# A GPS graph layer: graph attention, linear attention and ternary feed-forward

A Trainium2 kernel in raw Bass, and a series of changes to it. Each change is traced through the code, then its result is given.

The kernel normalises 625 rows of `x` in `NT` = 5 tiles of 125 partitions and transposes them for f32r projections split into a high and a low part. Meanwhile the vector engine builds one-hot rows from the edges and the tensor engine multiplies them into edge counts. The arena offsets fix `D` = 1024, `ET` = 80, `SEG` = 16 and `RING` = 8. Graph attention, linear attention and a ternary feed-forward follow, with sums held in PSUM. Each engine runs its own block, and counting semaphores such as `ln_a` (ten increments a row), `oh_ready`, `oh_used`, `row_t` and `bank_free` order them.

## The inputs

The reference program's inputs, by name, type and shape:

~~~text
x: float32 [625, 1024]
src: int32 [10000]
dst: int32 [10000]
L0_gnn_W: float32 [4, 1024, 256]
L0_gnn_a_l: float32 [4, 256]
L0_gnn_a_r: float32 [4, 256]
L0_mix_w_qkv: float32 [1024, 3072]
L0_mix_w_o: float32 [1024, 1024]
L0_ffn_weight: float32 [1024, 1024]
L0_ffn_bias: float32 [1024]
~~~

## The kernel

This version passes the check below. Parts that the changes do not touch are left out, as marked.

~~~python
import concourse.bass as bass
from concourse import mybir
from contextlib import ExitStack
def gps_layer(nc, x, edges, a_lr, weights, ffn_weights, bias, out):
    f32, f32r, bf16 = mybir.dt.float32, mybir.dt.float32r, mybir.dt.bfloat16
    f16, i16, i32, fp8 = mybir.dt.float16, mybir.dt.int16, mybir.dt.int32, mybir.dt.float8e4
    ALU, ACT = mybir.AluOpType, mybir.ActivationFunctionType
    AX = mybir.AxisListType
    ds = bass.ds
    N, D = x.shape
    P = 125
    NT = N // P
    KT = D // 128
    HEADS, F = 4, 256
    CH = 512
    DK, PAIR = 64, 128
    NPAIR = D // PAIR
    HP = NPAIR // 2
    E = edges.shape[1]
    ET = E // P
    SEG = ET // NT
    RING = SEG // 2
    STATS_AT = [0, 1, 2, 3, 5, 6, 6, 7, 7]
    QUAD = 4
    HALF = (N + 1) // 2 + 1
    NPAD = 2 * ((N + 1) // 2)
    BASE = 4096
    GROUP_SEGS = [(0, 1), (2, 3), (4,)]
    NG = len(GROUP_SEGS)
    assert max(len(g) for g in GROUP_SEGS) * SEG * P < BASE and NT * P == N and ET * P == E
    MAGIC = 12582912.0
    NEG = -1.0e38
    NEG_FLOOR = -4.0e37
    SLOPE, LN_EPS, DEN_EPS = 0.2, 1e-5, 1e-6
    Z_CH, KV_CH, Q_CH = 2, 4, 2
    RQ = (Z_CH + KV_CH) * KT
    UPS = 2 * NT
    NU = D // CH * KT
    ctx = ExitStack()
    with ctx:
        base = (nc.sbuf_base + 31) // 32 * 32
        AREA = 60480
        RAW, WHI, WLO = 126016, 134208, 142400
        KVO, CNT, MSK, ELB, GAT = 150592, 154752, 161024, 167296, 172320
        PHI, TERN, TMP, FRAW, IOTA, END = 174752, 184992, 193184, 203424, 207520, 208800
        ctx.enter_context(nc.sbuf_tensor("arena", [128, END], mybir.dt.uint8))
        def at(name, shape, dtype, offset):
            return nc.alloc_sbuf_tensor_at(name, shape, dtype, offset=base + offset)
        def sb(name, shape, dtype=f32):
            return ctx.enter_context(nc.sbuf_tensor(name, shape, dtype))
        x_sb = at("x_sb", [P, NT, D], f32, 0)
        act_hi = at("act_hi", [128, KT, N], f32r, 20480)
        act_lo = at("act_lo", [128, KT, N], f32r, 40480)
        z_hi = at("z_hi", [P, NT, D], f32r, AREA)
        z_lo = at("z_lo", [P, NT, D], f32r, AREA + 20480)
        k_sb = at("k_sb", [P, NT, CH], f32, AREA + 40960)
        v_sb = at("v_sb", [P, NT, HP, PAIR + 1], f32, AREA + 51200)
        onehot_dst = at("onehot_dst", [P, RING, NPAD], bf16, AREA)
        onehot_src = at("onehot_src", [P, RING, HALF], bf16, AREA + 20032)
        csum = at("csum", [P, NT, HALF], f32, AREA + 32768)
        row_t_sb = at("row_t_sb", [128, 2, 4, P], f32, AREA + 40960)
        alr = at("alr", [P, 2, D], f32, AREA + 48512)
        edge_i = at("edge_i", [P, 2, ET], i32, AREA + 56704)
        half_i = at("half_i", [P, 2, ET], i32, AREA + 57344)
        dst_f = at("dst_f", [P, ET], f32, AREA + 57984)
        src_half = at("src_half", [P, ET], f32, AREA + 58304)
        src_worth = at("src_worth", [P, ET], f32, AREA + 58624)
        wo_hi = at("wo_hi", [128, KT, D], f32r, AREA)
        wo_lo = at("wo_lo", [128, KT, D], f32r, AREA + 32768)
        w_raw = at("w_raw", [128, QUAD, CH], f32, RAW)
        w_hi = at("w_hi", [128, QUAD, CH], f32r, WHI)
        w_lo = at("w_lo", [128, QUAD, CH], f32r, WLO)
        tern = at("tern", [128, KT, D], fp8, TERN)
        kv_blocks = at("kv_blocks", [128, NPAIR, PAIR + 2], f32, KVO)
        counts = at("counts", [P, NT, NPAD], i16, CNT)
        no_edge = at("no_edge", [P, NT, NPAD], bf16, MSK)
        el_rows = at("el_rows", [P, 2, N], f32, ELB)
        q_t = at("q_t", [128, NPAIR, N], f32, CNT)
        packed = at("packed", [P, NG, NT, HALF], f32, GAT)
        score = at("score", [P, 2, N], f32, GAT)
        exp_a = at("exp_a", [P, N], f32, GAT + 5024)
        exp_b = at("exp_b", [P, N], f32, GAT + 7552)
        prob = at("prob", [P, 2, N], f32, GAT + 10080)
        pt_hi = at("pt_hi", [P, NT, P], f32r, GAT + 15104)
        pt_lo = at("pt_lo", [P, NT, P], f32r, GAT + 17632)
        diag = at("diag", [P, 2, NT, P], f32, GAT + 10080)
# ... lines 87 to 93 left out
        tmp = at("tmp", [P, NT, CH], f32, TMP)
        unpack = at("unpack", [P, NT, HALF], f32, TMP)
        rows = at("rows", [P, 2, D], f32, TMP)
        iota = at("iota", [P, NPAD], f16, IOTA)
        ident = sb("ident", [128, 128])
        ones = sb("ones", [128, 128])
# ... lines 100 to 109 left out
        gmax = sb("gmax", [1, 1])
        abs_sum = sb("abs_sum", [128, NU + 1])
        scales = sb("scales", [128, 8])
        ps = ctx.enter_context(nc.psum_tensor("ps", [128, 8, 512], f32))
        pt_ps = ps[:, 5:7, :].rearrange("p b (c q) -> p (b c) q", q=128)
        AGG = 7
        def sem(name):
            return ctx.enter_context(nc.semaphore(name))
        edges_in, alr_in, bias_in = sem("edges_in"), sem("alr_in"), sem("bias_in")
        row_t_in = sem("row_t_in")
        x_in = [sem(f"x_in{t}") for t in range(NT)]
        raw_in = [sem(f"raw_in{s}") for s in range(QUAD)]
        f_in = [sem(f"f_in{s}") for s in range(2)]
        consts = sem("consts")
# ... lines 124 to 127 left out
        bank_free = sem("bank_free")
        ln_a, ln_std = sem("ln_a"), sem("ln_std")
        row_mid, row_ready, row_t = sem("row_mid"), sem("row_ready"), sem("row_t")
        act_ready = sem("act_ready")
# ... lines 132 to 151 left out
        wo_done, x1, centred_in = sem("wo_done"), sem("x1"), sem("centred_in")
        gm, gm_ps = sem("gm"), sem("gm_ps")
        quant, quant_ps, quant_ready = sem("quant"), sem("quant_ps"), sem("quant_ready")
        biased, ffn_done, y_ready, stored = sem("biased"), sem("ffn_done"), sem("y_ready"), sem("stored")
        X1S = 14
        LNS = 10
        ELS = 4
        EL0 = 1 + Z_CH * NT * ELS
        QT_STEP = 2 * KT - NT
        TERN_FIRST = 6
        NUNIT = HEADS * NT
        UNIT_STEPS = [5, 6, 7, 9, 10, 11, 12, 13, 14, 15]
        EL_STEP = 3
        def unit(u):
            return u // NT, u % NT
        def stream_q(i):
            return RQ + i if i < QUAD else RQ + QUAD + 2 * (i - QUAD) + 1
        def stream_o(i):
            return RQ + QUAD + 2 * i if i < NU - QUAD else RQ + NU + i
        NSTREAM = RQ + 2 * NU
        EARLY = RQ + QUAD
        block = ctx.enter_context(nc.Block())
        @block.sync
        def _(sp):
            sp.dma_start(edge_i[:], edges.rearrange("a (p t) -> p a t", p=P)).then_inc(edges_in, 16)
            for t in range(NT):
                sp.dma_start(x_sb[:, t, :], x[t * P:(t + 1) * P, :]).then_inc(x_in[t], 16)
            for s in range(QUAD):
                sp.dma_start(w_raw[:, s, :], weights[s]).then_inc(raw_in[s], 16)
            sp.dma_start(alr[:], bass.AP(a_lr.tensor, 0, [[0, P], [1, 2 * D]])).then_inc(alr_in, 16)
            def load_quad(q):
                for s in range(QUAD):
                    sp.wait_ge(w_ready, q * QUAD + (s + 1 - QUAD))
                    sp.dma_start(w_raw[:, s, :], weights[ds(q * QUAD + s, 1)].rearrange("a p n -> p (a n)"))\
                      .then_inc(raw_in[s], 16)
            for s in range(2):
                sp.dma_start(f_raw[:, s, :], ffn_weights[s]).then_inc(f_in[s], 16)
            with sp.Fori(1, NU // 2) as h:
                for s in range(2):
                    sp.wait_ge(f_abs, h * 2 + (s - 1))
                    sp.dma_start(f_raw[:, s, :], ffn_weights[ds(h * 2 + s, 1)].rearrange("a p n -> p (a n)"))\
                      .then_inc(f_in[s], 16)
            for s in range(2):
                sp.wait_ge(f_abs, NU + s - 1)
                sp.dma_start(f_raw[:, s, :], ffn_weights[s]).then_inc(f_in[s], 16)
            QA = EARLY // QUAD + 1
            with sp.Fori(1, QA) as q:
                load_quad(q)
            with sp.Fori(QA, NSTREAM // QUAD) as q:
                load_quad(q)
                for s in range(2):
                    u = (q - QA) * 2 + (s + 2)
                    sp.wait_ge(f_tern, u - 1)
                    sp.dma_start(f_raw[:, s, :], ffn_weights[ds(u, 1)].rearrange("a p n -> p (a n)"))\
                      .then_inc(f_in[s], 16)
            for u in range(2 + 2 * (NSTREAM // QUAD - QA), NU):
                sp.wait_ge(f_tern, u - 1)
                sp.dma_start(f_raw[:, u % 2, :], ffn_weights[u]).then_inc(f_in[u % 2], 16)
            sp.wait_ge(qt_done, 2 * NT)
            sp.dma_start(bias_sb[:], bass.AP(bias.tensor, 0, [[0, P], [1, D]])).then_inc(bias_in, 16)
            for t in range(NT):
                for c in range(2):
                    sp.wait_ge(y_ready, 2 * t + c + 1)
                    sp.dma_start(out[t * P:(t + 1) * P, c * CH:(c + 1) * CH],
                                 x_sb[:, t, c * CH:(c + 1) * CH]).then_inc(stored, 16)
            sp.wait_ge(stored, 16 * 2 * NT)
        @block.gpsimd
        def _(pool):
            pool.iota(iota[:], [[1, NPAD]], base=0, channel_multiplier=0,
                      allow_small_or_imprecise_dtypes=True).then_inc(consts, 1)
            pool.memset(zeros[:], 0.0).then_inc(consts, 1)
# ... lines 223 to 228 left out
            def lo_quad(q):
                for s in range(QUAD):
                    pool.wait_ge(w_hi_ready, q * QUAD + (s + 1))
                    pool.tensor_tensor(w_lo[:, s, :], w_raw[:, s, :], w_hi[:, s, :].bitcast(f32),
                                       ALU.subtract).then_inc(w_ready, 1)
            lo_quad(0)
            for t in range(NT):
                for b in range(2):
                    pool.wait_ge(row_t_in, 2 * t + b + 1)
                    sl = (slice(None), slice(4 * b, 4 * b + 4), slice(t * P, (t + 1) * P))
                    pool.tensor_tensor(act_lo[sl], row_t_sb[:, b, :, :], act_hi[sl].bitcast(f32),
                                       ALU.subtract).then_inc(act_ready, 1)
            with pool.Fori(1, EARLY // QUAD) as q:
                lo_quad(q)
            def lo_q(i):
                pool.wait_ge(w_hi_ready, stream_q(i) + 1)
                pool.tensor_tensor(w_lo[:, i % QUAD, :], w_raw[:, stream_q(i) % QUAD, :],
                                   w_hi[:, i % QUAD, :].bitcast(f32), ALU.subtract).then_inc(w_ready, 1)
            def lo_o(i):
                c, k = i // KT, i % KT
                pool.wait_ge(w_hi_ready, stream_o(i) + 1)
                pool.tensor_tensor(wo_lo[:, k, c * CH:(c + 1) * CH], w_raw[:, stream_o(i) % QUAD, :],
                                   wo_hi[:, k, c * CH:(c + 1) * CH].bitcast(f32),
                                   ALU.subtract).then_inc(w_ready, 1)
            for i in range(NU):
                lo_o(i)
                if i + QUAD < NU:
                    lo_q(i + QUAD)
            pool.wait_ge(bias_in, 16)
            for t in range(NT):
                pool.wait_ge(centred_in, t + 1)
                pool.tensor_tensor(x_sb[:, t, :], x_sb[:, t, :], bias_sb[:], ALU.add).then_inc(biased, 1)
        @block.scalar
        def _(act):
            def hi_unit(slot):
                act.activation(w_hi[:, slot, :], w_raw[:, slot, :], ACT.Copy).then_inc(w_hi_ready, 1)
            def row(t):
                act.wait_ge(ln_a, LNS * t + 5)
                act.activation(ln[:, t, 1:2], ln[:, t, 0:1], ACT.Sqrt).then_inc(ln_std, 1)
                if t >= 2:
                    act.wait_ge(row_t, 2 * (t - 1))
                act.activation(rows[:, t % 2, :], x_sb[:, t, :], ACT.Identity, bias=ln[:, t, 7:8]).then_inc(row_mid, 1)
                act.wait_ge(row_mid, t + 1)
                act.wait_ge(ln_a, LNS * (t + 1))
                act.activation(rows[:, t % 2, :], rows[:, t % 2, :], ACT.Identity, scale=ln[:, t, 6:7])\
                   .then_inc(row_ready, 1)
            def split_rows(t):
                for b in range(2):
                    src = pt_ps[:, 4 * b:4 * b + 4, :P]
                    act.wait_ge(row_t, 2 * t + b + 1)
                    act.activation(act_hi[:, 4 * b:4 * b + 4, t * P:(t + 1) * P], src, ACT.Copy)
                    if t >= 1:
                        act.wait_ge(act_ready, 2 * (t - 1) + b + 1)
                    act.activation(row_t_sb[:, b, :, :], src, ACT.Copy).then_inc(row_t_in, 1)
            def copy_counts(g):
                for nt in range(NT):
                    act.wait_ge(count_done, g * NT + nt + 1)
                    act.activation(packed[:, g, nt, :], ps[:P, nt, :HALF], ACT.Copy).then_inc(bank_free, 1)
            def abs_of(pair):
                for u in (2 * pair, 2 * pair + 1):
                    act.wait_ge(f_in[u % 2], 16 * (u // 2 + 1))
                    act.activation(f_raw[:, u % 2, :], f_raw[:, u % 2, :], ACT.Abs,
                                   accum_out=abs_sum[:, u:u + 1]).then_inc(f_abs, 1)
            row(0)
            for s in range(QUAD):
                act.wait_ge(raw_in[s], 16)
                hi_unit(s)
            row(1)
            abs_of(0)
            for t in range(NT):
                split_rows(t)
                if t + 2 < NT:
                    abs_of(t * 2 + 1)
                    row(t + 2)
                    abs_of(t * 2 + 2)
                elif t + 2 == NT:
                    abs_of(NU // 2 - 1)
                if t in (0, 2):
                    copy_counts(t // 2)
            copy_counts(2)
            def step_split(ci, k, q):
                s = k % QUAD
                act.wait_ge(raw_in[s], q * 16 + 16)
                if k < KT - 1:
                    act.wait_ge(w_used, ci * (KT - 1) + (k + 1))
                else:
                    act.wait_ge(proj_done, ci * NT + NT)
                hi_unit(s)
            with act.Fori(0, Z_CH) as c:
                for k in range(KT - 1):
                    step_split(c, k, c * 2 + (k // QUAD + 1))
                for nt in range(NT):
                    act.wait_ge(proj_done, c * NT + (nt + 1))
                    act.wait_ge(z_used, c * NT + (nt + 1))
                    act.activation(tmp[:, nt, :], ps[:P, nt, :], ACT.Copy).then_inc(bank_free, 1)
                step_split(c, KT - 1, c * 2 + 2)
                for nt in range(NT):
                    act.wait_ge(bank_free, (c + NG) * NT + (nt + 1))
                    act.activation(z_hi[:, nt, ds(c * CH, CH)], tmp[:, nt, :], ACT.Copy).then_inc(z_hi_ready, 1)
            def phi(dst, ci, round_, between=None):
                def exp(nt):
                    act.wait_ge(kq_min, round_ * NT + (nt + 1))
                    act.activation(dst[:, nt, :], dst[:, nt, :], ACT.Exp).then_inc(kq_exp, 1)
                for nt in range(NT):
                    act.wait_ge(proj_done, ci * NT + (nt + 1))
                    act.wait_ge(kq_ready, round_ * NT + (nt + 1))
# ... lines 335 to 340 left out
            def exps_of(u, un):
                b = u % 2
                act.wait_ge(st, un * 6 + 6)
                act.wait_ge(pr, un * 2 + 1)
                act.activation(exp_a[:], score[:, b, :], ACT.Exp, bias=sm[:, u, 2:3]).then_inc(exps, 1)
                act.activation(exp_b[:], score[:, b, :], ACT.Exp, bias=sm[:, u, 3:4], scale=SLOPE).then_inc(exps, 1)
            with act.Fori(0, 2) as j:
                for g in range(2 * KT):
                    if g == EL_STEP + 1:
# ... lines 350 to 354 left out
                    if g in UNIT_STEPS:
                        u = UNIT_STEPS.index(g)
                        act.wait_ge(pt_done, j * UPS + (u + 1))
                        act.wait_ge(agg_done, j * UPS + (u + 1))
# ... lines 359 to 361 left out
                    def split():
                        ci = j * 2 + (Z_CH + g // KT)
                        step_split(ci, g % KT, ci * 2 + (g % KT // QUAD + 1))
                    if g == KT - 1:
                        phi(k_sb, j * 2 + Z_CH, j, split)
                    elif g == 2 * KT - 1:
                        for nt in range(NT):
                            act.wait_ge(proj_done, (j * 2 + (Z_CH + 1)) * NT + (nt + 1))
# ... lines 370 to 374 left out
                        split()
                    else:
                        split()
            def hi_at(dst, pos):
                act.wait_ge(raw_in[pos % QUAD], 16 * (pos // QUAD + 1))
                act.activation(dst, w_raw[:, pos % QUAD, :], ACT.Copy).then_inc(w_hi_ready, 1)
            def hi_q(i):
                ci, k = Z_CH + KV_CH + i // KT, i % KT
                if i + QUAD < NU:
                    if k < KT - 1:
                        act.wait_ge(w_used, ci * (KT - 1) + k + 1)
                    else:
                        act.wait_ge(proj_done, ci * NT + NT)
                    hi_at(w_hi[:, i % QUAD, :], stream_q(i + QUAD))
            def copy_q_t(i):
                c, t = i // NT, i % NT
                act.wait_ge(qt_done, i + 1)
                act.activation(q_t[:, HP * c:HP * c + HP, t * P:(t + 1) * P],
                               pt_ps[:, 4 * (i % 2):4 * (i % 2) + 4, :P], ACT.Copy).then_inc(qt_free, 1)
            act.wait_ge(agg_done, NUNIT + 1)
            act.wait_ge(kv_done, 2 * 2 + 1)
            for i in range(NU):
                ci = Z_CH + KV_CH + i // KT
                hi_at(wo_hi[:, i % KT, i // KT * CH:(i // KT + 1) * CH], stream_o(i))
                if i % KT == KT - 1:
                    phi(phi_q, ci, 2 + i // KT, lambda: hi_q(i))
                else:
                    hi_q(i)
                if i >= QT_STEP:
# ... lines 404 to 406 left out
            def second_ln(t):
                act.wait_ge(x1, X1S * t + 7)
                act.activation(centred[:, t, :], x_sb[:, t, :], ACT.Identity, bias=ln[:, t, 7:8]).then_inc(centred_in, 1)
                act.activation(ln[:, t, 1:2], ln[:, t, 0:1], ACT.Sqrt).then_inc(ln_std, 1)
# ... lines 411 to 428 left out
        def _(dve):
            def rstd_step(i, c, signal, n):
                if i > 0:
                    dve.wait_ge(signal, n + i)
                if i == 0:
                    dve.reciprocal(c[:, 2:3], c[:, 1:2]).then_inc(signal, 1)
                elif i == 1:
                    dve.tensor_tensor(c[:, 3:4], c[:, 2:3], c[:, 2:3], ALU.mult).then_inc(signal, 1)
                elif i == 2:
                    dve.tensor_tensor(c[:, 4:5], c[:, 3:4], c[:, 0:1], ALU.mult).then_inc(signal, 1)
                elif i == 3:
                    dve.tensor_scalar(c[:, 5:6], c[:, 4:5], -0.5, 1.5, ALU.mult, ALU.add).then_inc(signal, 1)
                else:
                    dve.tensor_tensor(c[:, 6:7], c[:, 5:6], c[:, 2:3], ALU.mult).then_inc(signal, 1)
            dve.wait_ge(edges_in, 16)
            dve.tensor_copy(dst_f[:], edge_i[:, 1, :]).then_inc(idx, 1)
            dve.tensor_scalar(half_i[:, 0, :], edge_i[:, 0, :], 1, None, ALU.arith_shift_right).then_inc(idx, 1)
            dve.tensor_scalar(half_i[:, 1, :], edge_i[:, 0, :], 1, None, ALU.bitwise_and).then_inc(idx, 1)
            dve.wait_ge(idx, 3)
            dve.tensor_copy(src_half[:], half_i[:, 0, :]).then_inc(idx, 1)
            dve.tensor_scalar(src_worth[:], half_i[:, 1, :], float(BASE - 1), 1.0, ALU.mult, ALU.add).then_inc(idx, 1)
            dve.wait_ge(idx, 5)
            dve.wait_ge(consts, 5)
            def onehots(n, s):
                dve.wait_ge(oh_used, n * SEG + (s + 1))
                dve.tensor_scalar(onehot_dst[:, s % RING, :], iota[:], dst_f[:, ds(n * SEG + s, 1)], None,
                                  ALU.is_equal).then_inc(oh_ready, 1)
                dve.tensor_scalar(onehot_src[:, s % RING, :], iota[:, :HALF], src_half[:, ds(n * SEG + s, 1)],
                                  src_worth[:, ds(n * SEG + s, 1)], ALU.is_equal, ALU.mult).then_inc(oh_ready, 1)
            def statistics(n, step):
                row = x_sb[:, ds(n, 1), :].rearrange("p a d -> p (a d)")
                c = ln[:, ds(n, 1), :].rearrange("p a d -> p (a d)")
                if step < 2:
                    if step == 0:
                        for a in ([n] if isinstance(n, int) else range(2, NT)):
                            dve.wait_ge(x_in[a], 16)
                    dve.bn_stats(bn[:, step, :], row[:, step * CH:(step + 1) * CH]).then_inc(ln_a, 1)
                elif step == 2:
                    dve.bn_aggr(mv[:], bn[:].rearrange("p a b -> p (a b)")).then_inc(ln_a, 1)
                elif step == 3:
                    dve.wait_ge(ln_a, n * LNS + 3)
                    dve.tensor_scalar(c[:, 0:1], mv[:, 1:2], LN_EPS, None, ALU.add).then_inc(ln_a, 1)
                    dve.tensor_scalar(c[:, 7:8], mv[:, 0:1], -1.0, None, ALU.mult).then_inc(ln_a, 1)
                else:
                    if step == 4:
                        dve.wait_ge(ln_std, n + 1)
                    rstd_step(step - 4, c, ln_a, n * LNS + 5)
            def segment(n, rows_at):
                for s in range(SEG):
                    steps = [(t, i) for t, first in rows_at for i, at_ in enumerate(STATS_AT) if first + at_ == s]
                    for t, step in steps:
                        if step == 2:
                            dve.wait_ge(ln_a, t * LNS + 2)
                    onehots(n, s)
                    for t, step in steps:
                        statistics(t, step)
            segment(0, [(0, 0), (1, 8)])
            with dve.Fori(1, NT - 1) as n:
                segment(n, [(n + 1, 2)])
            segment(NT - 1, [])
            dve.wait_ge(f_abs, NU)
            dve.reduce_sum(abs_sum[:, NU:NU + 1], abs_sum[:, :NU], axis=AX.X).then_inc(fscale, 1)
            dve.wait_ge(row_t, 2 * NT)
            ups = 0
            dve.wait_ge(bank_free, NG * NT)
            for g in range(NG):
                pk, un, cs = packed[:, g, :, :], unpack[:], csum[:]
                dve.tensor_scalar(un, pk, -BASE / 2.0 + 48.0, 1.0 / BASE, ALU.add, ALU.mult).then_inc(up, 1)
                ups += 1
                dve.wait_ge(up, ups)
                dve.tensor_scalar(un, un, MAGIC, MAGIC, ALU.add, ALU.subtract).then_inc(up, 1)
                ups += 1
                dve.wait_ge(up, ups)
                dve.scalar_tensor_tensor(pk, un, -float(BASE), pk, ALU.mult, ALU.add).then_inc(up, 1)
                if g == 0:
                    dve.tensor_copy(cs, un).then_inc(up, 1)
                elif g < NG - 1:
                    dve.tensor_tensor(cs, cs, un, ALU.add).then_inc(up, 1)
                else:
                    dve.tensor_tensor(counts[:, :, 1:NPAD:2], cs[:, :, :NPAD // 2], un[:, :, :NPAD // 2],
                                      ALU.add).then_inc(up, 1)
                ups += 2
                dve.wait_ge(up, ups)
            for g in range(1, NG - 1):
                dve.tensor_tensor(packed[:, 0, :, :], packed[:, 0, :, :], packed[:, g, :, :], ALU.add).then_inc(up, 1)
                ups += 1
                dve.wait_ge(up, ups)
            dve.tensor_tensor(counts[:, :, 0:NPAD:2], packed[:, 0, :, :NPAD // 2],
                              packed[:, NG - 1, :, :NPAD // 2], ALU.add).then_inc(up, 1)
            ups += 1
            dve.wait_ge(up, ups)
# ... lines 520 to 524 left out
            dve.sem_inc(el, 1)
            with dve.Fori(0, Z_CH) as c:
                for nt in range(NT):
                    for a in range(2):
# ... lines 529 to 550 left out
            def phi(dst, round_, ci):
                def end(nt):
                    dve.wait_ge(kq_exp, round_ * NT + (nt + 1))
                    dve.scalar_tensor_tensor(dst[:, nt, :], tmp[:, nt, :], 1.0, dst[:, nt, :],
                                             ALU.add, ALU.max).then_inc(kq_ready, 1)
                for nt in range(NT):
                    dve.wait_ge(bank_free, (ci + NG) * NT + (nt + 1))
                    dve.tensor_scalar(dst[:, nt, :], tmp[:, nt, :], 0.0, None, ALU.min).then_inc(kq_min, 1)
                    if nt >= 1:
                        end(nt - 1)
                end(NT - 1)
# ... lines 562 to 580 left out
            def probs(u, j):
                a, dt = unit(u)
                un = j * UPS + u
                dve.wait_ge(exps, un * 2 + 2)
                dve.tensor_tensor(exp_a[:], exp_a[:], exp_b[:], ALU.max).then_inc(pr, 1)
                dve.wait_ge(pr, un * 2 + 2)
                dve.tensor_tensor_reduce(out=prob[:, u % 2, :], in0=exp_a[:], in1=counts[:, dt, :N], scale=1.0,
                                         scalar=0.0, op0=ALU.mult, op1=ALU.add,
                                         accum_out=ssum[:, u:u + 1]).then_inc(pr, 1)
            def take(u, j):
                un = j * UPS + u
                dve.wait_ge(pt_hi_ready, un + 1)
                dve.tensor_tensor(pt_lo[:], pt_ps[:P, 0:NT, :P], pt_hi[:].bitcast(f32),
                                  ALU.subtract).then_inc(pt_ready, 1)
            def add_gat(u, j):
                a, dt = unit(u)
                un = j * UPS + u
                dve.tensor_scalar(rsum[:, u:u + 1], ssum[:, u:u + 1], 1e-30, None, ALU.max).then_inc(rs, 1)
                dve.wait_ge(rs, un * 2 + 1)
                dve.reciprocal(rsum[:, u:u + 1], rsum[:, u:u + 1]).then_inc(rs, 1)
                dve.wait_ge(rs, un * 2 + 2)
                dve.wait_ge(agg_done, un + 2)
                cols = ds(j * 2 * F + a * F, F)
                dve.scalar_tensor_tensor(x_sb[:, dt, cols], ps[:P, AGG, :F], rsum[:, u:u + 1],
                                         x_sb[:, dt, cols], ALU.mult, ALU.add).then_inc(agg_free, 1)
            with dve.Fori(0, 2) as j:
                for a in range(2):
                    for s in range(NT):
# ... lines 609 to 634 left out
            def ternary(u):
                b, c, k = u % 2, u // KT, u % KT
                dve.wait_ge(f_in[b], 16 * ((NU + u) // 2 + 1))
                if u >= 2:
                    dve.wait_ge(f_tern, u - 1)
                dve.tensor_scalar(above[:, b, :], f_raw[:, b, :], scales[:, 1:2], None, ALU.is_gt,
                                  saturate=False).then_inc(f_above, 1)
                dve.wait_ge(f_above, u + 1)
                dve.scalar_tensor_tensor(tern[:, k, c * CH:(c + 1) * CH], f_raw[:, b, :], scales[:, 2:3],
                                         above[:, b, :], ALU.is_lt, ALU.subtract,
                                         saturate=False).then_inc(f_tern, 1)
            for u in range(TERN_FIRST):
                ternary(u)
            phi(phi_q, 2, Z_CH + KV_CH)
            for u in range(TERN_FIRST, NU):
                ternary(u)
            phi(phi_q, 3, Z_CH + KV_CH + 1)
            PB = [3, 3, 2]
            def attention(t):
                for b, n in enumerate(PB):
                    dve.wait_ge(num_done, 3 * t + b + 1)
                    src = ps[:P, 5 + b, :n * (PAIR + 2)].rearrange("p (r f) -> p r f", f=PAIR + 2)
# ... lines 657 to 661 left out
                if t >= 2:
                    dve.wait_ge(attn_t, 2 * (t - 1))
                for b, n in enumerate(PB):
                    for h in range(2):
                        src = ps[:P, 5 + b, :n * (PAIR + 2)].rearrange("p (r f) -> p r f", f=PAIR + 2)
# ... lines 667 to 670 left out
            def attn_split(t):
                for b in range(2):
                    dve.wait_ge(attn_hi, 2 * t + b + 1)
                    sl = (slice(None), slice(4 * b, 4 * b + 4), slice(t * P, (t + 1) * P))
                    dve.tensor_tensor(act_lo[sl], ps[:, 4 + b, :].rearrange("p (c q) -> p c q", q=128)[:, :, :P],
                                      act_hi[sl].bitcast(f32), ALU.subtract).then_inc(attn_lo, 1)
# ... lines 677 to 719 left out
            def quantise(t):
                dve.tensor_scalar(rows[:, t % 2, :], centred[:, t, :], ln[:, t, 5:6], 127.0,
                                  ALU.mult, ALU.min).then_inc(quant, 1)
                dve.wait_ge(quant, 3 + 2 * t + 1)
                dve.tensor_scalar(rows[:, t % 2, :], rows[:, t % 2, :], -128.0, MAGIC, ALU.max, ALU.add).then_inc(quant, 1)
            def finish(t):
                dve.wait_ge(biased, t + 1)
                for c in range(2):
                    dve.wait_ge(ffn_done, 2 * t + c + 1)
                    dve.scalar_tensor_tensor(x_sb[:, t, c * CH:(c + 1) * CH], ps[:P, 2 * (t % 2) + c, :],
                                             scales[:P, 5:6], x_sb[:, t, c * CH:(c + 1) * CH],
                                             ALU.mult, ALU.add).then_inc(y_ready, 1)
# ... lines 732 to 739 left out
        def _(pe):
            def three_pass(dst, a, b, first, last):
                pe.matmul(dst, a[0], b[0], start=first, stop=False)
                pe.matmul(dst, a[0], b[1], start=False, stop=False)
                return pe.matmul(dst, a[1], b[0], start=False, stop=last)
            def row_transposes(n):
                pe.wait_ge(row_ready, n + 1)
                for b in range(2):
                    if n > 0:
                        pe.wait_ge(row_t_in, 2 * (n - 1) + b + 1)
                    for c in range(4):
                        last = pe.transpose(pt_ps[:, 4 * b + c, :P],
                                            rows[:, n % 2, (4 * b + c) * 128:(4 * b + c + 1) * 128], ident[:P, :P])
                    last.then_inc(row_t, 1)
            def count(half, end):
                with pe.Fori(half, end) as q:
                    for s in range(RING):
                        pe.wait_ge(oh_ready, q * (2 * RING) + (2 * s + 2))
                        for nt in range(NT):
                            last = pe.matmul(ps[:P, nt, :HALF], onehot_dst[:, s, nt * P:(nt + 1) * P],
                                             onehot_src[:, s, :], start=False, stop=False)
                        last.then_inc(oh_used, 1)
            pe.sem_inc(oh_used, RING)
            pe.wait_ge(consts, 5)
            for g, segs in enumerate(GROUP_SEGS):
                for nt in range(NT):
                    if g > 0:
                        pe.wait_ge(bank_free, (g - 1) * NT + nt + 1)
                    pe.matmul(ps[:P, nt, :HALF], zeros[:], iota[:, :HALF], start=True, stop=False)
                for n in segs:
                    if n >= 1:
                        row_transposes(n - 1)
                    if n < NT - 1:
                        count(2 * n, 2 * n + 2)
                    else:
                        count(2 * n, 2 * n + 1)
                        row_transposes(n)
                        count(2 * n + 1, 2 * n + 2)
                    if n == segs[-1]:
                        for nt in range(NT):
                            pe.matmul(ps[:P, nt, :HALF], zeros[:], iota[:, :HALF], start=False,
                                      stop=True).then_inc(count_done, 1)
            pe.wait_ge(act_ready, 2 * NT)
            def step(ci, k, unit_no, slot):
                pe.wait_ge(w_ready, unit_no)
                for nt in range(NT):
                    if k == 0:
                        pe.wait_ge(bank_free, (ci + NG - 1) * NT + (nt + 1))
                    rws = slice(nt * P, (nt + 1) * P)
                    last = three_pass(ps[:P, nt, :], (act_hi[:, k, rws], act_lo[:, k, rws]),
                                      (w_hi[:, slot, :], w_lo[:, slot, :]), k == 0, k == KT - 1)
                    if k == KT - 1:
                        last.then_inc(proj_done, 1)
                if k < KT - 1:
                    last.then_inc(w_used, 1)
            with pe.Fori(0, Z_CH) as c:
                for k in range(KT):
                    step(c, k, c * KT + (k + 1), k % QUAD)
            pe.wait_ge(fscale, 1)
            pe.matmul(ps[:, 7, 0:1], ones[:], abs_sum[:, NU:NU + 1], start=True, stop=True).then_inc(fs_ps, 1)
            pe.sem_inc(kv_done, 1)
            pe.sem_inc(agg_done, 1)
            pe.sem_inc(agg_free, 1)
            pe.sem_inc(kv_free, 1)
            with pe.Fori(0, 2) as j:
                for g in range(2 * KT):
                    u = UNIT_STEPS.index(g) if g in UNIT_STEPS else None
                    if u is not None:
                        a, dt = unit(u)
# ... lines 809 to 813 left out
                    ci = j * 2 + (Z_CH + g // KT)
                    step(ci, g % KT, ci * KT + (g % KT + 1), g % QUAD)
                    if g == EL_STEP:
                        for a in range(2):
                            pe.wait_ge(el, j * (2 * NT) + (EL0 + a * NT + NT))
                            if a == 1:
                                pe.wait_ge(el_free, j * 2 + 1)
                            else:
                                pe.wait_ge(kv_free, j * 8 + 1)
                            for s in range(NT):
# ... lines 824 to 843 left out
            def q_transposes(i):
                pe.wait_ge(kq_ready, 3 * NT + i + 1)
                if i >= 2:
                    pe.wait_ge(qt_free, i - 1)
                for r in range(HP):
                    last = pe.transpose(pt_ps[:, 4 * (i % 2) + r, :P], phi_q[:, i % NT, r * 128:(r + 1) * 128],
                                        ident[:P, :P])
                last.then_inc(qt_done, 1)
            for i in range(NU):
                if i == QT_STEP:
                    pe.wait_ge(kv_free, 2 * 8 + 1)
                if i >= QT_STEP:
                    q_transposes(i - QT_STEP)
                step(Z_CH + KV_CH + i // KT, i % KT, stream_q(i) + 1, i % QUAD)
            for i in range(NT, 2 * NT):
                q_transposes(i)
            def numerator(t):
                for r in range(NPAIR):
                    b, i = r // 3, r % 3
                    last = pe.matmul(ps[:P, 5 + b, i * (PAIR + 2):(i + 1) * (PAIR + 2)],
                                     q_t[:, r, t * P:(t + 1) * P], kv_blocks[:, r, :], start=True, stop=True)
                    if i == 2 or r == NPAIR - 1:
                        last.then_inc(num_done, 1)
            def attn_transposes(t):
                for b in range(2):
                    pe.wait_ge(attn_ready, 6 * (t + 1))
                    for c in range(4):
                        last = pe.transpose(ps[:, 4 + b, c * 128:c * 128 + P],
                                            rows[:, t % 2, (4 * b + c) * 128:(4 * b + c + 1) * 128], ident[:P, :P])
                    last.then_inc(attn_t, 1)
# ... lines 874 to 898 left out
            def quant_transposes(t):
                pe.wait_ge(quant, 3 + 2 * (t + 1))
                for b in range(2):
                    if t > 0:
                        pe.wait_ge(quant_ready, 2 * (t - 1) + b + 1)
                    for c in range(4):
                        last = pe.transpose(ps[:, 6 + b, c * 128:c * 128 + P],
                                            rows[:, t % 2, (4 * b + c) * 128:(4 * b + c + 1) * 128], ident[:P, :P])
                    last.then_inc(quant_ps, 1)
            quant_transposes(0)
            pe.wait_ge(f_tern, NU)
            for t in range(NT):
                if t + 1 < NT:
# ... lines 912 to 920 left out
def _units(w):
    rows, cols = w.shape
    return w.reshape(rows // 128, 128, cols // 512, 512).transpose(2, 0, 1, 3).reshape(-1, 128, 512)
def _lay_out(src, dst, W, a_l, a_r, w_qkv, w_o, weight):
    import numpy as np
    heads, d, f = W.shape
    z = _units(W.transpose(1, 0, 2).reshape(d, heads * f))
    q, k, v = (_units(w_qkv[:, i * d:(i + 1) * d]) for i in range(3))
    o = _units(w_o)
    h = len(k) // 2
    first = 4
    mixed = [q[:first]]
    for i in range(len(o)):
        mixed.append(o[i:i + 1])
        if i + first < len(q):
            mixed.append(q[i + first:i + first + 1])
    weights = np.concatenate([z, k[:h], v[:h], k[h:], v[h:], *mixed])
    return {
        "edges": np.stack([src, dst]),
        "a_lr": np.stack([a_l.reshape(-1), a_r.reshape(-1)]),
        "weights": weights,
        "ffn_weights": _units(weight.T),
    }
def kernel(x, src, dst, L0_gnn_W, L0_gnn_a_l, L0_gnn_a_r, L0_mix_w_qkv, L0_mix_w_o, L0_ffn_weight, L0_ffn_bias):
# ... lines 945 to 953 left out
    args = [nc.dram_tensor(k, v.shape, mybir.dt.from_np(v.dtype), kind="ExternalInput").ap()
            for k, v in arrays.items()]
    out = nc.dram_tensor("out_0", x.shape, mybir.dt.float32, kind="ExternalOutput").ap()
# ... lines 957 to 960 left out
~~~

## The check

Each version is built for the chip and then run in the instruction-level simulator with its race detector on. The run must end, and the outputs must be finite and agree with the reference within bounds. A version can fail by a data race (a PSUM bank conflict among them), a semaphore race, a deadlock, NaN or inf, wrong values, a read of memory that it has not written, or a refusal by the build. The simulator fills memory that was never written with NaN and refuses most reads of bytes that still belong to an earlier tile.

## Change 1, to the kernel above

This one passes the check and is taken as given; a later change starts from it.

~~~diff
--- before.py
+++ after.py
@@ -20,7 +20,7 @@
     ET = E // P
     SEG = ET // NT
     RING = SEG // 2
-    STATS_AT = [0, 1, 2, 3, 5, 6, 6, 7, 7]
+    STATS_AT = [0, 1, 2, 3, 6, 7, 8, 9, 10]
     QUAD = 4
     HALF = (N + 1) // 2 + 1
     NPAD = 2 * ((N + 1) // 2)
@@ -293,16 +293,14 @@
             for s in range(QUAD):
                 act.wait_ge(raw_in[s], 16)
                 hi_unit(s)
-            row(1)
             abs_of(0)
             for t in range(NT):
                 split_rows(t)
-                if t + 2 < NT:
+                if t + 1 < NT:
                     abs_of(t * 2 + 1)
-                    row(t + 2)
-                    abs_of(t * 2 + 2)
-                elif t + 2 == NT:
-                    abs_of(NU // 2 - 1)
+                    row(t + 1)
+                    if t < NT - 2:
+                        abs_of(t * 2 + 2)
                 if t in (0, 2):
                     copy_counts(t // 2)
             copy_counts(2)
@@ -459,9 +457,6 @@
                 row = x_sb[:, ds(n, 1), :].rearrange("p a d -> p (a d)")
                 c = ln[:, ds(n, 1), :].rearrange("p a d -> p (a d)")
                 if step < 2:
-                    if step == 0:
-                        for a in ([n] if isinstance(n, int) else range(2, NT)):
-                            dve.wait_ge(x_in[a], 16)
                     dve.bn_stats(bn[:, step, :], row[:, step * CH:(step + 1) * CH]).then_inc(ln_a, 1)
                 elif step == 2:
                     dve.bn_aggr(mv[:], bn[:].rearrange("p a b -> p (a b)")).then_inc(ln_a, 1)
@@ -473,19 +468,19 @@
                     if step == 4:
                         dve.wait_ge(ln_std, n + 1)
                     rstd_step(step - 4, c, ln_a, n * LNS + 5)
-            def segment(n, rows_at):
+            def segment(n, arrived):
                 for s in range(SEG):
-                    steps = [(t, i) for t, first in rows_at for i, at_ in enumerate(STATS_AT) if first + at_ == s]
-                    for t, step in steps:
-                        if step == 2:
-                            dve.wait_ge(ln_a, t * LNS + 2)
+                    if s == STATS_AT[2]:
+                        dve.wait_ge(ln_a, n * LNS + 2)
                     onehots(n, s)
-                    for t, step in steps:
-                        statistics(t, step)
-            segment(0, [(0, 0), (1, 8)])
-            with dve.Fori(1, NT - 1) as n:
-                segment(n, [(n + 1, 2)])
-            segment(NT - 1, [])
+                    if s in STATS_AT:
+                        if s == STATS_AT[0]:
+                            for t in arrived:
+                                dve.wait_ge(x_in[t], 16)
+                        statistics(n, STATS_AT.index(s))
+            segment(0, [0])
+            with dve.Fori(1, NT) as n:
+                segment(n, range(1, NT))
             dve.wait_ge(f_abs, NU)
             dve.reduce_sum(abs_sum[:, NU:NU + 1], abs_sum[:, :NU], axis=AX.X).then_inc(fscale, 1)
             dve.wait_ge(row_t, 2 * NT)
~~~

## Change 2, on top of change 1

This one passes the check and is taken as given; some later changes start from it.

~~~diff
--- before.py
+++ after.py
@@ -20,7 +20,7 @@
     ET = E // P
     SEG = ET // NT
     RING = SEG // 2
-    STATS_AT = [0, 1, 2, 3, 6, 7, 8, 9, 10]
+    STATS_AT = [1, 2, 3, 4, 8, 9, 10, 11, 12]
     QUAD = 4
     HALF = (N + 1) // 2 + 1
     NPAD = 2 * ((N + 1) // 2)
@@ -176,8 +176,8 @@
             sp.dma_start(edge_i[:], edges.rearrange("a (p t) -> p a t", p=P)).then_inc(edges_in, 16)
             for t in range(NT):
                 sp.dma_start(x_sb[:, t, :], x[t * P:(t + 1) * P, :]).then_inc(x_in[t], 16)
-            for s in range(QUAD):
-                sp.dma_start(w_raw[:, s, :], weights[s]).then_inc(raw_in[s], 16)
+                if t < QUAD:
+                    sp.dma_start(w_raw[:, t, :], weights[t]).then_inc(raw_in[t], 16)
             sp.dma_start(alr[:], bass.AP(a_lr.tensor, 0, [[0, P], [1, 2 * D]])).then_inc(alr_in, 16)
             def load_quad(q):
                 for s in range(QUAD):
@@ -284,8 +284,8 @@
                 for nt in range(NT):
                     act.wait_ge(count_done, g * NT + nt + 1)
                     act.activation(packed[:, g, nt, :], ps[:P, nt, :HALF], ACT.Copy).then_inc(bank_free, 1)
-            def abs_of(pair):
-                for u in (2 * pair, 2 * pair + 1):
+            def abs_of(us):
+                for u in us:
                     act.wait_ge(f_in[u % 2], 16 * (u // 2 + 1))
                     act.activation(f_raw[:, u % 2, :], f_raw[:, u % 2, :], ACT.Abs,
                                    accum_out=abs_sum[:, u:u + 1]).then_inc(f_abs, 1)
@@ -293,16 +293,20 @@
             for s in range(QUAD):
                 act.wait_ge(raw_in[s], 16)
                 hi_unit(s)
-            abs_of(0)
-            for t in range(NT):
-                split_rows(t)
-                if t + 1 < NT:
-                    abs_of(t * 2 + 1)
-                    row(t + 1)
-                    if t < NT - 2:
-                        abs_of(t * 2 + 2)
-                if t in (0, 2):
-                    copy_counts(t // 2)
+            split_rows(0)
+            row(1)
+            abs_of(range(0, 4))
+            copy_counts(0)
+            split_rows(1)
+            row(2)
+            abs_of(range(4, 10))
+            split_rows(2)
+            row(3)
+            abs_of(range(10, NU))
+            copy_counts(1)
+            split_rows(3)
+            row(4)
+            split_rows(4)
             copy_counts(2)
             def step_split(ci, k, q):
                 s = k % QUAD
~~~

## Change 3, to the kernel above

~~~diff
--- before.py
+++ after.py
@@ -20,7 +20,7 @@
     ET = E // P
     SEG = ET // NT
     RING = SEG // 2
-    STATS_AT = [0, 1, 2, 3, 5, 6, 6, 7, 7]
+    STATS_AT = [0, 1, 2, 3, 5, 6, 7, 8, 9]
     QUAD = 4
     HALF = (N + 1) // 2 + 1
     NPAD = 2 * ((N + 1) // 2)
@@ -475,7 +475,7 @@
                     rstd_step(step - 4, c, ln_a, n * LNS + 5)
             def segment(n, rows_at):
                 for s in range(SEG):
-                    steps = [(t, i) for t, first in rows_at for i, at_ in enumerate(STATS_AT) if first + at_ == s]
+                    steps = [(t, STATS_AT.index(s - at_)) for t, at_ in rows_at if s - at_ in STATS_AT]
                     for t, step in steps:
                         if step == 2:
                             dve.wait_ge(ln_a, t * LNS + 2)
~~~

The change spreads the nine statistics steps over distinct offsets up to 9 and looks each step up with `STATS_AT.index`, keeping row 1's start at 8. Two things are to be checked: whether the `ln_a` waits of rows 0 and 1 keep their meaning where the rows share an `s`, and whether every step of each row is issued within `range(SEG)`.

Row 0's steps at 0, 1, 2, 3, 5, 6 and 7 bring `ln_a` to 8, since step 3 gives two. At `s` = 8 row 0's step 7 makes 9, and row 1's first `bn_stats`, at the same `s`, makes 10. Row 0's last step, the write of `c[:, 6:7]`, comes at `s` = 9, behind two more one-hot operations, and is the eleventh increment.

The scalar engine in `row(0)` passes `act.wait_ge(ln_a, LNS * (t + 1))` at 10. Only nine of those ten belong to row 0, and the tenth is row 1's `bn_stats`. The activation with `scale=ln[:, t, 6:7]` therefore reads column 6 of `ln` with no wait that covers its writer: a race on `ln`.

The second place fails too. From a start of 8, row 1's last two steps fall at 16 and 17, outside `range(SEG)`, and its count stays two short. That is met later: row 1's step 4 waits on `ln_std` at 2, which `row(1)` gives only after `row(0)` has issued the unordered read.

Verdict: it fails with a data race.

Result: the version failed with a data race.

~~~text
RaceCondition: Single-core race (core 0)
READ(ln) without proper synchronization with prior op WRITE(ln) which is DVE instruction #36, but this READ is only synchronized with DVE instructions through #33.
Prior Instruction I-1337 : DVE TensorTensor wait:S[ln_a]>=9 out=[dt.float32@ln_set+6:[[45, 125], [1, 1]]] in=[dt.float32@ln_set+5:[[45, 125], [1, 1]], dt.float32@ln_set+2:[[45, 125], [1, 1]]] op=AluOpType.mult  update:S[ln_a]++1
Current Instruction I-418 : ACT Activation wait:S[ln_a]>=10 out=[dt.float32@rows_94_set:[[2048, 125], [1, 1024]]] in=[dt.float32@rows_94_set:[[2048, 125], [1, 1024]], 0, dt.float32@ln_set+6:[[45, 125], [1, 1]], 0] func=ActivationFunctionType.Identity  update:S[row_ready]++1
~~~

## Change 4, on top of change 2

~~~diff
--- before.py
+++ after.py
@@ -176,8 +176,8 @@
             sp.dma_start(edge_i[:], edges.rearrange("a (p t) -> p a t", p=P)).then_inc(edges_in, 16)
             for t in range(NT):
                 sp.dma_start(x_sb[:, t, :], x[t * P:(t + 1) * P, :]).then_inc(x_in[t], 16)
-                if t < QUAD:
-                    sp.dma_start(w_raw[:, t, :], weights[t]).then_inc(raw_in[t], 16)
+            for s in range(QUAD):
+                sp.dma_start(w_raw[:, s, :], weights[s]).then_inc(raw_in[s], 16)
             sp.dma_start(alr[:], bass.AP(a_lr.tensor, 0, [[0, P], [1, 2 * D]])).then_inc(alr_in, 16)
             def load_quad(q):
                 for s in range(QUAD):
~~~

The change issues all `x_sb` loads first and the four opening `w_raw` loads after them, instead of interleaving the two. Two things are to be checked: whether every first use of `w_raw` and `x_sb` waits on its own `raw_in` or `x_in` semaphore rather than on issue order, and whether no engine's wait for a later load can hold up work that an earlier one needs.

`hi_unit(s)` on the scalar engine stands behind `act.wait_ge(raw_in[s], 16)`, and each of the four opening loads has its own `raw_in[s]`. Pool reads `w_raw` only after `w_hi_ready`, which `hi_unit` raises. Row 0's `bn_stats` follows the wait on `x_in[0]`, and segment 1 waits on `x_in[1]` to `x_in[4]` before row 1 is read. The scalar engine's read of `x_sb` in `row` follows `ln_a`, which those `bn_stats` raise. The Trainium skill's DMA page says that the full 16 means the data has landed, so no use rests on the order of issue.

On the sync engine the edge load, five `x_sb` loads, four `w_raw` loads, `alr` and two `f_raw` loads have no `wait_ge` among them. They are issued whatever the other engines do. After `row(0)` the scalar engine holds `split_rows(0)` until the `raw_in` semaphores reach 16, and the vector engine holds row 1's statistics until all of `x` is in. Neither wait is for something that depends on the work held, so no circle closes.

Verdict: it passes the check.

Result: the version passed the check.

## Change 5, on top of change 2

~~~diff
--- before.py
+++ after.py
@@ -176,8 +176,8 @@
             sp.dma_start(edge_i[:], edges.rearrange("a (p t) -> p a t", p=P)).then_inc(edges_in, 16)
             for t in range(NT):
                 sp.dma_start(x_sb[:, t, :], x[t * P:(t + 1) * P, :]).then_inc(x_in[t], 16)
-                if t < QUAD:
-                    sp.dma_start(w_raw[:, t, :], weights[t]).then_inc(raw_in[t], 16)
+            for s in range(QUAD):
+                sp.dma_start(w_raw[:, s, :], weights[s]).then_inc(raw_in[s], 16)
             sp.dma_start(alr[:], bass.AP(a_lr.tensor, 0, [[0, P], [1, 2 * D]])).then_inc(alr_in, 16)
             def load_quad(q):
                 for s in range(QUAD):
@@ -474,8 +474,6 @@
                     rstd_step(step - 4, c, ln_a, n * LNS + 5)
             def segment(n, arrived):
                 for s in range(SEG):
-                    if s == STATS_AT[2]:
-                        dve.wait_ge(ln_a, n * LNS + 2)
                     onehots(n, s)
                     if s in STATS_AT:
                         if s == STATS_AT[0]:
~~~

The change issues the opening `w_raw` loads after all the `x_sb` loads and drops the `ln_a` wait ahead of the third statistics step in `segment`. Two things are to be checked: whether the early uses of `w_raw` and `x_sb` rest on `raw_in` and `x_in` alone, and whether both `bn_stats` writes to `bn` are ordered before `bn_aggr` reads it.

`hi_unit(s)` follows `act.wait_ge(raw_in[s], 16)`, and the sync engine issues all nine opening loads of `x_sb` and `w_raw` without a wait. Row 0's `bn_stats` follows `x_in[0]`, the later rows follow `x_in[1]` to `x_in[4]`. The first place holds.

In segment 0 the two `bn_stats` are issued at `s` = 1 and 2 and write the halves of `bn`. At `s` = 3 `onehots(0, 3)` and then `bn_aggr` follow, and the latter reads all of `bn`. The only wait there is for `oh_used` at 4, already met by the initial 8, and it says nothing about the vector engine's own writes. The last wait on that engine's own work was `dve.wait_ge(idx, 5)`, ahead of both `bn_stats`. So `bn_aggr` reads `bn` with no semaphore behind either write, a race. The next wait on `ln_a`, for `n * LNS + 3`, comes after `bn_aggr`.

The Trainium skill's VectorE page reports that one intervening operation removed the stale reads it measured. Two stand here, so the rule broken is the race detector's.

Verdict: it fails with a data race.

Result: the version failed with a data race.

~~~text
RaceCondition: Single-core race (core 0)
READ(bn) without proper synchronization with prior op WRITE(bn) which is DVE instruction #10, but this READ is only synchronized with DVE instructions through #5.
Prior Instruction I-1295 : DVE BNStats wait:S[x_in0]>=16 out=[dt.float32@bn_set:[[12, 125], [1, 6]]] in=[dt.float32@x_sb_49_set:[[5120, 125], [1, 512]]]  update:S[ln_a]++1
Current Instruction I-1303 : DVE BNStatsAggregate out=[dt.float32@mv_set:[[2, 125], [1, 2]]] in=[dt.float32@bn_set:[[12, 125], [1, 12]]]  update:S[ln_a]++1
~~~
